# A change to a kernel

A Trainium2 kernel in Tile. Each change is traced through the code before it is run; then its result is given, and at the end why.

## The inputs

From the reference program:

~~~python
kernel_name = 'mk_recurrent_d2_jaxref_r4_5bc175'
~~~

The reference program's inputs, by name, type and shape:

~~~text
L0_attn_x: float32 [4, 1024, 256]
L0_attn_Wz: float32 [256, 256]
L0_attn_bz: float32 [256]
L0_attn_Wh: float32 [256, 256]
L0_attn_bh: float32 [256]
L0_ffn_gate_weight: float32 [16, 256]
L0_ffn_e_bias: float32 [16]
L0_ffn_gate_proj: float32 [16, 128, 256]
L0_ffn_up_proj: float32 [16, 128, 256]
L0_ffn_down_proj: float32 [16, 256, 128]
L1_attn_theta: float32 [16, 16]
L1_attn_W_c: float32 [256, 256]
L1_attn_b_c: float32 [256]
L1_ffn_router_w: float32 [16, 256]
L1_ffn_correction_bias: float32 [16]
L1_ffn_gate_w: float32 [16, 256, 64]
L1_ffn_up_w: float32 [16, 256, 64]
L1_ffn_down_w: float32 [16, 64, 256]
L1_ffn_shared_gate_w: float32 [512, 256]
L1_ffn_shared_up_w: float32 [512, 256]
L1_ffn_shared_down_w: float32 [256, 512]
~~~

## The kernel

This version passes the check below.

~~~python
from contextlib import ExitStack
import concourse.bass as bass
from concourse.bass_types import dram_disjoint_views
import concourse.tile as tile
from concourse import mybir
from concourse.masks import make_identity
from concourse._compat import with_exitstack
F32 = mybir.dt.float32
F16 = mybir.dt.float16
I32 = mybir.dt.int32
AF = mybir.ActivationFunctionType
ALU = mybir.AluOpType
AX = mybir.AxisListType
P = 128
B, S, D = 4, 1024, 256
NT = S // P
KC = D // P
TB = 512
NQ = S // TB
NS = TB // P
XB, GB, RB, QB, OB = 5, 3, 3, 3, 3
E, G = 16, 4
TOPK = 4
GROUPS0 = ((0, 1), (2, 3))
QUAD = 4
UNIT1 = 2 * P
I1 = 64
WE = 3 * D
def slot_tiles(n, unit):
    most = (n * TOPK // unit + E - 1) * unit // P
    return -(-most // QUAD) * QUAD
EPS = 1e-5
BIG = 1e30
TWO_PI_NORMED = (6.28125, 0.0019353071795864769)
TWO_PI_ANY = (6.28125, 0.00193500518798828125, 3.0199159819567e-07)
INV_2PI = 0.15915494309189535
MARK = P / 2 + 0.5
MAGIC = 12582912.0
HALF_PI = 1.5707963267948966
@with_exitstack
def two_layer_kernel(
    ctx: ExitStack,
    tc: tile.TileContext,
    x: bass.AP,
    wzh: bass.AP,
    b_zh: bass.AP,
    r0w: bass.AP,
    r0b: bass.AP,
    w0: bass.AP,
    theta: bass.AP,
    wc: bass.AP,
    bc: bass.AP,
    r1w: bass.AP,
    r1b: bass.AP,
    w1: bass.AP,
    gus1w: bass.AP,
    ds1w: bass.AP,
    out: bass.AP,
):
    nc = tc.nc
    const = ctx.enter_context(tc.tile_pool(name="const", bufs=1))
    wpool = ctx.enter_context(tc.tile_pool(name="wpool", bufs=1))
    xpool = ctx.enter_context(tc.tile_pool(name="xpool", bufs=1))
    work = ctx.enter_context(tc.tile_pool(name="work", bufs=2))
    small = ctx.enter_context(tc.tile_pool(name="small", bufs=2))
    psum = ctx.enter_context(tc.tile_pool(name="psum", bufs=2, space=bass.MemoryType.PSUM))
    def bank(tag, bufs):
        return psum.tile([P, 512], F32, tag=tag, name=tag, bufs=bufs)
    def halves(dram, b):
        return dram[b].rearrange("(c p) d -> p c d", p=P)
    def load_half(dram, b, q, tag="x", bufs=XB):
        t = xpool.tile([P, NS, D], F32, tag=tag, name=f"{tag}_half", bufs=bufs)
        nc.sync.dma_start(out=t, in_=halves(dram, b)[:, q * NS : (q + 1) * NS, :])
        return t
    x1 = nc.dram_tensor("x1", (B, S, D), F32).ap()
    r0w_sb = const.tile([P, KC, E], F32, tag="r0w", name="r0w_sb")
    nc.sync.dma_start(out=r0w_sb, in_=r0w)
    r0b_sb = const.tile([P, E], F32, tag="r0b", name="r0b_sb")
    nc.sync.dma_start(out=r0b_sb, in_=r0b.partition_broadcast(P))
    wzh_sb = const.tile([P, KC, 2 * D], F32, tag="wzh", name="wzh_sb")
    nc.sync.dma_start(out=wzh_sb, in_=wzh)
    bzh_sb = const.tile([P, 2 * KC], F32, tag="bzh", name="bzh_sb")
    nc.sync.dma_start(out=bzh_sb, in_=b_zh)
    th_sb = const.tile([P, KC], F32, tag="theta", name="th_sb")
    nc.sync.dma_start(out=th_sb, in_=theta)
    wc_sb = const.tile([P, KC, D], F32, tag="wc", name="wc_sb")
    nc.sync.dma_start(out=wc_sb, in_=wc)
    bc_sb = const.tile([P, D], F32, tag="bc", name="bc_sb")
    nc.sync.dma_start(out=bc_sb, in_=bc.partition_broadcast(P))
    r1w_sb = const.tile([P, KC, E], F32, tag="r1w", name="r1w_sb")
    nc.sync.dma_start(out=r1w_sb, in_=r1w)
    r1b_sb = const.tile([P, E], F32, tag="r1b", name="r1b_sb")
    nc.sync.dma_start(out=r1b_sb, in_=r1b.partition_broadcast(P))
    ident = const.tile([P, P], F32, tag="ident", name="ident")
    make_identity(nc, ident)
    runs = {}
    for n in (G, E):
        m = const.tile([P, 2 * NT, n], F32, tag=f"run{n}", name=f"run{n}")
        nc.gpsimd.memset(m, 1.0)
        nc.gpsimd.memset(m[:, :, 0:1], 0.0)
        runs[n] = m
    ones = const.tile([P, P], F32, tag="ones", name="ones")
    nc.gpsimd.memset(ones, 1.0)
    before_ = const.tile([P, P], F32, tag="before", name="before_")
    nc.gpsimd.memset(before_, 1.0)
    nc.gpsimd.affine_select(
        out=before_, in_=before_, compare_op=ALU.is_gt, fill=0.0, base=0, pattern=[[1, P]], channel_multiplier=-1
    )
    NU = max(slot_tiles(B * S, UNIT1) * P // UNIT1, *(slot_tiles(len(g) * S, P) for g in GROUPS0))
    count0 = const.tile([P, NU], F32, tag="count0", name="count0")
    nc.gpsimd.iota(count0, [[1, NU]], base=0, channel_multiplier=0, allow_small_or_imprecise_dtypes=True)
    half_pi = const.tile([P, 1], F32, tag="half_pi", name="half_pi")
    nc.gpsimd.memset(half_pi, HALF_PI)
    hb_sb = const.tile([P, 2 * KC], F32, tag="hb", name="hb_sb")
    nc.vector.tensor_scalar(hb_sb, bzh_sb, 0.5, None, ALU.mult)
    b21_sb = const.tile([P, 2 * KC], F32, tag="b21", name="b21_sb")
    nc.vector.tensor_scalar(b21_sb, bzh_sb, 2.0, 1.0, ALU.mult, ALU.add)
    half = const.tile([P, 1], F32, tag="half", name="half")
    nc.gpsimd.memset(half, 0.5)
    def cos_reduced(dst, src, tmp, parts):
        nc.vector.tensor_scalar(tmp, src, INV_2PI, MAGIC, ALU.mult, ALU.add)
        nc.vector.tensor_scalar(tmp, tmp, MAGIC, None, ALU.subtract)
        at = src
        for part in parts:
            nc.vector.scalar_tensor_tensor(dst, tmp, -part, at, ALU.mult, ALU.add)
            at = dst
        nc.vector.scalar_tensor_tensor(dst, dst, -1.0, dst, ALU.mult, ALU.max)
    cth_tmp = const.tile([P, KC], F32, tag="cth_tmp", name="cth_tmp")
    cth = const.tile([P, KC], F32, tag="cth", name="cth")
    cos_reduced(cth, th_sb, cth_tmp, TWO_PI_ANY)
    nc.scalar.activation(cth, cth, AF.Sin, bias=half_pi, scale=-1.0)
    def norms(halves_):
        n = len(halves_) * NS
        mv = small.tile([P, n, 2], F32, tag="mv", name="mv", bufs=1)
        for i, t in enumerate(halves_):
            stats = small.tile([P, NS, 6], F32, tag="stats", name="stats")
            for c in range(NS):
                nc.vector.bn_stats(stats[:, c, :], t[:, c, :])
                nc.vector.bn_aggr(mv[:, i * NS + c, :], stats[:, c, :])
        va = small.tile([P, n], F32, tag="va", name="va", bufs=1)
        nc.vector.tensor_scalar(va, mv[:, :, 1], EPS, None, ALU.add)
        y = small.tile([P, n], F32, tag="rstd", name="rstd")
        nc.scalar.activation(y, va, AF.Sqrt)
        nc.vector.reciprocal(y, y)
        t = small.tile([P, n], F32, tag="newton", name="newton", bufs=1)
        nc.vector.tensor_tensor(t, y, y, ALU.mult)
        nc.vector.tensor_tensor(t, t, va, ALU.mult)
        nc.vector.tensor_scalar(t, t, -0.5, 1.5, ALU.mult, ALU.add)
        nc.vector.tensor_tensor(y, y, t, ALU.mult)
        shift = small.tile([P, n], F32, tag="shift", name="shift")
        nc.vector.scalar_tensor_tensor(shift, mv[:, :, 0], -1.0, y, ALU.mult, ALU.mult)
        return [(shift[:, i * NS : (i + 1) * NS], y[:, i * NS : (i + 1) * NS]) for i in range(len(halves_))]
    def norm_transposed(halves_, stat, tag):
        xnT = work.tile([P, KC, S], F32, tag="xnT", name="xnT", bufs=2)
        for q in range(NQ):
            xn = halves_[q]
            shift, rstd = stat[q]
            for s in range(NS):
                nc.scalar.activation(
                    xn[:, s, :], xn[:, s, :], AF.Identity, bias=shift[:, s : s + 1], scale=rstd[:, s : s + 1]
                )
            for kc in range(KC):
                tp = bank(tag, 2)
                for s in range(NS):
                    nc.tensor.transpose(tp[:, s * P : (s + 1) * P], xn[:, s, kc * P : (kc + 1) * P], ident)
                if kc == 0:
                    nc.vector.tensor_copy(xnT[:, kc, q * TB : (q + 1) * TB], tp)
                else:
                    nc.scalar.copy(xnT[:, kc, q * TB : (q + 1) * TB], tp)
        return xnT
    def chosen(v, least, quota, n):
        nt = v.shape[1]
        shape = [P, nt, n]
        flat = "p t n -> p (t n)"
        gt = small.tile(shape, F32, tag=f"gt{n}", name=f"gt{n}", bufs=1)
        nc.vector.tensor_tensor(gt, v, least.to_broadcast(shape), ALU.is_gt)
        eq = small.tile(shape, F32, tag=f"eq{n}", name=f"eq{n}", bufs=1)
        nc.vector.tensor_tensor(eq, v, least.to_broadcast(shape), ALU.is_equal)
        above = small.tile([P, nt, 1], F32, tag="above", name="above", bufs=1)
        nc.vector.tensor_reduce(above, gt, AX.X, ALU.add)
        place = small.tile(shape, F32, tag=f"place{n}", name=f"place{n}", bufs=1)
        nc.vector.tensor_tensor_scan(
            place.rearrange(flat), runs[n][:, 0:nt, :].rearrange(flat), eq.rearrange(flat), 0.0, ALU.mult, ALU.add
        )
        nc.vector.tensor_tensor(place, place, above.to_broadcast(shape), ALU.add)
        nc.vector.scalar_tensor_tensor(
            eq.rearrange(flat), place.rearrange(flat), float(quota), eq.rearrange(flat), ALU.is_le, ALU.mult
        )
        nc.vector.tensor_tensor(gt, gt, eq, ALU.add)
        return gt
    def two_of_four(v, tag):
        m = v.shape[1] // 4
        tt = nc.vector.tensor_tensor
        pair = v.rearrange("p (n two) -> p n two", two=2)
        hi = small.tile([P, 2 * m], F32, tag=f"hi{tag}", name=f"hi{tag}", bufs=1)
        lo = small.tile([P, 2 * m], F32, tag=f"lo{tag}", name=f"lo{tag}", bufs=1)
        tt(hi, pair[:, :, 0], pair[:, :, 1], ALU.max)
        tt(lo, pair[:, :, 0], pair[:, :, 1], ALU.min)
        hi2 = hi.rearrange("p (n two) -> p n two", two=2)
        lo2 = lo.rearrange("p (n two) -> p n two", two=2)
        first = small.tile([P, m], F32, tag=f"first{tag}", name=f"first{tag}", bufs=1)
        second = small.tile([P, m], F32, tag=f"second{tag}", name=f"second{tag}", bufs=1)
        rest = small.tile([P, m], F32, tag=f"rest{tag}", name=f"rest{tag}", bufs=1)
        tt(first, hi2[:, :, 0], hi2[:, :, 1], ALU.max)
        tt(second, hi2[:, :, 0], hi2[:, :, 1], ALU.min)
        tt(rest, lo2[:, :, 0], lo2[:, :, 1], ALU.max)
        tt(second, second, rest, ALU.max)
        return first, second
    def route(xnTs, rw, rb, masked_low, tag):
        nt = len(xnTs) * NT
        shape = [P, nt, E]
        flat = "p t e -> p (t e)"
        lg = bank(tag, 2)
        for i, xnT in enumerate(xnTs):
            for c in range(NT):
                at = (i * NT + c) * E
                for kc in range(KC):
                    nc.tensor.matmul(
                        lg[:, at : at + E],
                        lhsT=xnT[:, kc, c * P : (c + 1) * P],
                        rhs=rw[:, kc, :],
                        start=(kc == 0),
                        stop=(kc == KC - 1),
                    )
        sc = small.tile(shape, F32, tag="sc", name="sc", bufs=1)
        nc.scalar.activation(sc.rearrange(flat), lg[:, 0 : nt * E], AF.Tanh, scale=0.5)
        nc.vector.tensor_scalar(sc, sc, 0.5, 0.5, ALU.mult, ALU.add)
        sb = small.tile(shape, F32, tag="sb", name="sb", bufs=1)
        nc.vector.tensor_tensor(sb, sc, rb.unsqueeze(1).to_broadcast(shape), ALU.add)
        first, second = two_of_four(sb.rearrange(flat), "e")
        gs = small.tile([P, nt, G], F32, tag="gs", name="gs", bufs=1)
        gflat = "p t g -> p (t g)"
        nc.vector.tensor_tensor(gs.rearrange(gflat), first, second, ALU.add)
        _, least = two_of_four(gs.rearrange(gflat), "g")
        gm = chosen(gs, least.unsqueeze(2), 2, G)
        four = [P, nt, G, E // G]
        grouped = "p t (g k) -> p t g k"
        nc.vector.tensor_tensor(
            sb.rearrange(grouped, g=G), sb.rearrange(grouped, g=G), gm.unsqueeze(3).to_broadcast(four), ALU.mult
        )
        if masked_low:
            pen = small.tile([P, nt, G], F32, tag="pen", name="pen", bufs=1)
            nc.vector.tensor_scalar(pen, gm, BIG, -BIG, ALU.mult, ALU.add)
            nc.vector.tensor_tensor(
                sb.rearrange(grouped, g=G), sb.rearrange(grouped, g=G), pen.unsqueeze(3).to_broadcast(four), ALU.add
            )
        top = small.tile([P, nt, 8], F32, tag="top", name="top", bufs=1)
        for c in range(nt):
            nc.vector.max(top[:, c, :], sb[:, c, :])
        em = chosen(sb, top[:, :, 3:4], 4, E)
        nc.vector.tensor_tensor(sc, sc, em, ALU.mult)
        return em, sc
    def normalized(comb):
        nt = comb.shape[1]
        den = small.tile([P, nt, 1], F32, tag="cden", name="cden", bufs=1)
        nc.vector.tensor_reduce(den, comb, AX.X, ALU.add)
        nc.vector.tensor_scalar(den, den, 2.0, 2e-20, ALU.mult, ALU.add)
        nc.vector.reciprocal(den, den)
        nc.vector.tensor_tensor(comb, comb, den.to_broadcast([P, nt, E]), ALU.mult)
        return comb
    def places(em, g, unit, step):
        nt = em.shape[1]
        nu = slot_tiles(nt * P, unit) * P // unit
        shape = [P, nt, E]
        flat = "p t e -> p (t e)"
        inside = bank("tp", 2)
        nc.tensor.matmul(inside[:, 0 : nt * E], lhsT=before_, rhs=em.rearrange(flat), start=True, stop=True)
        total = bank("tp", 2)
        nc.tensor.matmul(total[:, 0 : nt * E], lhsT=ones, rhs=em.rearrange(flat), start=True, stop=True)
        in_tile = total[:, 0 : nt * E].rearrange("p (t e) -> p t e", e=E)
        tot = small.tile([P, E, nt], F32, tag=f"eq{E}", name="tot", bufs=1)
        nc.vector.tensor_copy(tot.rearrange("p e t -> p t e"), in_tile)
        upto = small.tile([P, E, nt], F32, tag=f"place{E}", name="upto", bufs=1)
        nc.vector.tensor_tensor_scan(
            upto.rearrange("p e t -> p (e t)"),
            ones[:, 0:1].to_broadcast([P, E * nt]),
            tot.rearrange("p e t -> p (e t)"),
            0.0,
            ALU.mult,
            ALU.add,
        )
        ends = small.tile([P, E + 1], F32, tag="ends", name="ends", bufs=1)
        nc.vector.memset(ends[:, 0:1], 0.0)
        nc.vector.tensor_copy(ends[:, 1 : E + 1], upto[:, :, nt - 1])
        tiles = small.tile([P, E], F32, tag="tiles", name="tiles", bufs=1)
        nc.vector.tensor_tensor(tiles, ends[:, 1 : E + 1], ends[:, 0:E], ALU.subtract)
        nc.vector.tensor_scalar(tiles, tiles, 1.0 / unit, 0.5 - 0.5 / unit, ALU.mult, ALU.add)
        nc.vector.tensor_scalar(tiles, tiles, MAGIC, None, ALU.add)
        nc.vector.tensor_scalar(tiles, tiles, MAGIC, None, ALU.subtract)
        last = small.tile([P, E], F32, tag="last", name="last", bufs=1)
        nc.vector.tensor_tensor_scan(last, ones[:, 0:E], tiles, 0.0, ALU.mult, ALU.add)
        base = small.tile([P, E, 1], F32, tag="base", name="base", bufs=1)
        nc.vector.tensor_tensor(base[:, :, 0], last, tiles, ALU.subtract)
        nc.vector.tensor_scalar(base, base, float(unit), MARK, ALU.mult, ALU.add)
        nc.vector.tensor_tensor(base[:, :, 0], base[:, :, 0], ends[:, 0:E], ALU.subtract)
        nc.vector.tensor_tensor(upto, upto, tot, ALU.subtract)
        nc.vector.tensor_tensor(upto, upto, base.to_broadcast([P, E, nt]), ALU.add)
        pos = small.tile(shape, F32, tag=f"eq{E}", name="pos", bufs=1)
        nc.vector.tensor_tensor(
            pos, inside[:, 0 : nt * E].rearrange("p (t e) -> p t e", e=E), upto.rearrange("p e t -> p t e"), ALU.add
        )
        nc.vector.tensor_tensor(em, pos, em, ALU.mult)
        pos = em
        top = small.tile([P, nt, 8], F32, tag="slot", name="slot", bufs=1)
        for c in range(nt):
            nc.vector.max(top[:, c, :], pos[:, c, :])
        mark = top[:, :, 0:TOPK]
        rest = small.tile([P, nt, TOPK], F32, tag="ptile", name="ptile", bufs=1)
        nc.vector.tensor_scalar(rest, mark, 1.0 / P, MAGIC, ALU.mult, ALU.add)
        nc.vector.tensor_scalar(rest, rest, MAGIC, 1.0 - QUAD * P, ALU.subtract, ALU.mult)
        nc.vector.scalar_tensor_tensor(rest, mark, float(QUAD), rest, ALU.mult, ALU.add)
        quad = small.tile([P, nt, TOPK], F32, tag="pin", name="pin", bufs=1)
        nc.vector.tensor_scalar(quad, mark, 1.0 / (QUAD * P), 0.5 / QUAD - 0.75, ALU.mult, ALU.add)
        nc.vector.tensor_scalar(quad, quad, MAGIC, None, ALU.add)
        nc.vector.tensor_scalar(quad, quad, MAGIC, float(QUAD * P - QUAD), ALU.subtract, ALU.mult)
        row = small.tile([P, nt, TOPK], I32, tag=f"row{g}", name="row", bufs=1)
        nc.vector.scalar_tensor_tensor(row, quad, QUAD * P - 1.0 - QUAD * MARK, rest, ALU.add, ALU.add)
        expert = small.tile([1, nu, 1], F32, tag="expert", name="expert", bufs=1)
        for t in range(0, nu, 16):
            n = min(16, nu - t)
            done = small.tile([1, n, E], F32, tag="wide", name="done")
            nc.vector.tensor_tensor(
                done,
                last[0:1, :].unsqueeze(1).to_broadcast([1, n, E]),
                count0[0:1, t : t + n].unsqueeze(2).to_broadcast([1, n, E]),
                ALU.is_le,
            )
            nc.vector.tensor_reduce(expert[:, t : t + n, :], done, AX.X, ALU.add)
        of_unit = small.tile([1, nu], I32, tag=f"of_unit{g}", name="of_unit", bufs=1)
        nc.vector.tensor_scalar(of_unit, expert[:, :, 0], float(E - 1), float(step), ALU.min, ALU.mult)
        return row, top, of_unit
    def weights_by_slot(comb, top, pos, g):
        nt = comb.shape[1]
        w = small.tile([P, nt, TOPK], F32, tag=f"wk{g}", name="wk", bufs=1)
        for i in range(0, nt, NS):
            ts = slice(i, i + NS)
            shape = [P, NS, TOPK, E]
            hit = small.tile(shape, F32, tag="wide", name="hit")
            nc.vector.tensor_tensor(
                hit,
                pos[:, ts, :].unsqueeze(2).to_broadcast(shape),
                top[:, ts, 0:TOPK].unsqueeze(3).to_broadcast(shape),
                ALU.is_equal,
            )
            nc.vector.tensor_tensor(hit, hit, comb[:, ts, :].unsqueeze(2).to_broadcast(shape), ALU.mult)
            nc.vector.tensor_reduce(w[:, ts, :].unsqueeze(3), hit, AX.X, ALU.add)
        return w
    def twice_silu(dst, t, v):
        nc.scalar.activation(t, v, AF.Tanh, scale=0.5)
        nc.vector.scalar_tensor_tensor(dst, t, 1.0, v, ALU.add, ALU.mult)
    def offset(table, engine, u, cache, most):
        if u not in cache:
            n = min(8, table.shape[1] - u)
            _, values = nc.values_load_multi_w_load_instructions(
                table[0:1, u : u + n],
                engines=[engine],
                min_val=0,
                max_val=most,
                skip_runtime_bounds_check_because="the kernel holds it to the last expert's",
            )
            for i, v in enumerate(values):
                cache[u + i] = v
        return cache[u]
    G1 = len(GROUPS0)
    NSLOT = [slot_tiles(len(s) * S, P) for s in GROUPS0] + [slot_tiles(B * S, UNIT1)]
    rows_in = [nc.dram_tensor(f"rows_in{g}", (n * P, D), F32).ap() for g, n in enumerate(NSLOT)]
    rows_out = [nc.dram_tensor(f"rows_out{g}", (n * P, D), F32).ap() for g, n in enumerate(NSLOT)]
    hidden_rows = nc.dram_tensor("hidden_rows", (B, S, D), F32).ap()
    def by_quads(rows):
        return rows.rearrange("(n p i) d -> n p i d", p=P, i=QUAD)
    def gru(xnT, b):
        hT = work.tile([P, KC, S], F32, tag="big_a", name="hT", bufs=2)
        for q in range(NQ):
            cols = slice(q * TB, (q + 1) * TB)
            for c in range(KC):
                pk, pp = bank("mm", 2), bank("mm", 2)
                for ps, c0 in ((pk, c * P), (pp, D + c * P)):
                    for kc in range(KC):
                        nc.tensor.matmul(
                            ps,
                            lhsT=wzh_sb[:, kc, c0 : c0 + P],
                            rhs=xnT[:, kc, cols],
                            start=(kc == 0),
                            stop=(kc == KC - 1),
                        )
                co = work.tile([P, TB], F32, tag="sg", name="co", bufs=4)
                tg = work.tile([P, TB], F32, tag="act", name="tg", bufs=4)
                v1 = work.tile([P, TB], F32, tag="sg", name="v1", bufs=4)
                nc.scalar.activation(co, pk, AF.Tanh, bias=hb_sb[:, c : c + 1], scale=0.5)
                nc.scalar.activation(tg, pp, AF.Tanh, bias=hb_sb[:, KC + c : KC + c + 1], scale=0.5)
                nc.scalar.activation(v1, pp, AF.Identity, bias=b21_sb[:, KC + c : KC + c + 1], scale=2.0)
                nc.scalar.activation(co, co, AF.Identity, bias=half, scale=-0.5)
                nc.vector.scalar_tensor_tensor(tg, tg, 1.0, v1, ALU.add, ALU.max)
                nc.vector.scalar_tensor_tensor(tg, co, 1.0, tg, ALU.subtract, ALU.mult)
                before = -1.0 if q == 0 else hT[:, c, q * TB - 1 : q * TB]
                nc.vector.tensor_tensor_scan(hT[:, c, cols], co, tg, before, ALU.mult, ALU.add)
            hr = work.tile([P, NS, D], F32, tag="o", name="hr", bufs=OB)
            for s0 in range(0, NS, 2):
                tp = bank("tp", 2)
                for s in (s0, s0 + 1):
                    t = q * NS + s
                    for kc in range(KC):
                        at = (s - s0) * D + kc * P
                        nc.tensor.transpose(tp[:, at : at + P], hT[:, kc, t * P : (t + 1) * P], ident)
                nc.scalar.copy(hr[:, s0 : s0 + 2, :].rearrange("p s d -> p (s d)"), tp)
            nc.scalar.dma_start(out=halves(hidden_rows, b)[:, q * NS : (q + 1) * NS, :], in_=hr)
    def dispatch(g, tokens, row):
        n = len(tokens) * NS * TOPK
        views = dram_disjoint_views(rows_in[g], n)
        for i in range(n):
            c, k = divmod(i, TOPK)
            nc.gpsimd.indirect_dma_start(
                out=views[i],
                out_offset=bass.IndirectOffsetOnAxis(ap=row[:, c, k : k + 1], axis=0),
                in_=tokens[c // NS][:, c % NS, :],
                in_offset=None,
            )
    def experts0(g, of_tile):
        ns = of_tile.shape[1]
        per = QUAD // 2
        offsets, loaded, made = {}, {}, {}
        expert = lambda t: offset(of_tile, mybir.EngineType.PE, t, offsets, (E - 1) * WE)
        def turn(j):
            if j % per == 0:
                xs = work.tile([P, QUAD, D], F32, tag="q", name="xs", bufs=QB)
                nc.scalar.dma_start(out=xs, in_=by_quads(rows_in[g])[j // per])
                loaded[j // per] = xs
            xs = loaded[j // per]
            tp = bank("tp", 2)
            for i in range(2):
                for kc in range(KC):
                    at = (i * KC + kc) * P
                    nc.tensor.transpose(
                        tp[:, at : at + P], xs[:, j % per * 2 + i, kc * P : (kc + 1) * P], ident
                    )
            xT = work.tile([P, 2, KC, P], F32, tag="act", name="xT", bufs=4)
            nc.scalar.copy(xT.rearrange("p i k t -> p (i k t)"), tp)
            return xT
        def hidden(j, xT):
            ps = bank("gu", 2)
            for i in range(2):
                off = expert(2 * j + i)
                for kc in range(KC):
                    nc.tensor.matmul(
                        ps[:, i * D : (i + 1) * D],
                        lhsT=xT[:, i, kc, :],
                        rhs=w0_sb[:, bass.ds(off + kc * D, D)],
                        start=(kc == 0),
                        stop=(kc == KC - 1),
                    )
            gu = ps.rearrange("p (i w h) -> p i w h", i=2, w=2)
            sg = work.tile([P, 2, P], F32, tag="sg", name="sg0", bufs=4)
            h = work.tile([P, 2, P], F32, tag="act", name="h0", bufs=4)
            twice_silu(h, sg, gu[:, :, 0, :])
            nc.vector.tensor_tensor(h, h, gu[:, :, 1, :], ALU.mult)
            return h
        def turn_hidden(h):
            tp = bank("tp", 2)
            for i in range(2):
                nc.tensor.transpose(tp[:, i * P : (i + 1) * P], h[:, i, :], ident)
            hT = work.tile([P, 2, P], F32, tag="sg", name="hT0", bufs=4)
            nc.vector.tensor_copy(hT.rearrange("p i t -> p (i t)"), tp[:, 0 : 2 * P])
            return hT
        def down(j, hT):
            ps = bank("acc", 2)
            for i in range(2):
                nc.tensor.matmul(
                    ps[:, i * D : (i + 1) * D],
                    lhsT=hT[:, i, :],
                    rhs=w0_sb[:, bass.ds(expert(2 * j + i) + 2 * D, D)],
                    start=True,
                    stop=True,
                )
            if j % per == 0:
                made[j // per] = work.tile([P, QUAD, D], F32, tag="o", name="o", bufs=OB)
            o = made[j // per]
            to = o[:, j % per * 2 : j % per * 2 + 2, :].rearrange("p i d -> p (i d)")
            if j % per == per - 1:
                nc.scalar.copy(to, ps)
                nc.scalar.dma_start(out=by_quads(rows_out[g])[j // per], in_=o)
            else:
                nc.vector.tensor_copy(to, ps)
        n = ns // 2
        xT, h, hT = {}, {}, {}
        for j in range(-2, n + 1):
            if j + 2 < n:
                xT[j + 2] = turn(j + 2)
            if 0 <= j + 1 < n:
                h[j + 1] = hidden(j + 1, xT.pop(j + 1))
            if 0 <= j < n:
                hT[j] = turn_hidden(h.pop(j))
            if 0 <= j - 1:
                down(j - 1, hT.pop(j - 1))
            yield
    def gathered(r, g, row, c):
        for k in range(TOPK):
            nc.gpsimd.indirect_dma_start(
                out=r[:, k, :],
                out_offset=None,
                in_=rows_out[g],
                in_offset=bass.IndirectOffsetOnAxis(ap=row[:, c, k : k + 1], axis=0),
            )
    def silu_twice_rows(y):
        for s in range(0, NS, 2):
            t = work.tile([P, 2, D], F32, tag="t", name="t", bufs=1)
            twice_silu(y[:, s : s + 2, :], t, y[:, s : s + 2, :])
    def gated0(g, i, b, row, w):
        for q in range(NQ):
            xs = load_half(x, b, q, "g", GB)
            hr = load_half(hidden_rows, b, q, "g", GB)
            y = work.tile([P, NS, D], F32, tag="y", name="y", bufs=2)
            for s in range(NS):
                c = i * NT + q * NS + s
                r = work.tile([P, TOPK, D], F32, tag="r", name="r", bufs=RB)
                gathered(r, g, row, c)
                nc.scalar.activation(y[:, s, :], r[:, 0, :], AF.Identity, scale=w[:, c, 0:1])
                for k in range(1, TOPK):
                    nc.vector.scalar_tensor_tensor(
                        y[:, s, :], r[:, k, :], w[:, c, k : k + 1], y[:, s, :], ALU.mult, ALU.add
                    )
            silu_twice_rows(y)
            nc.vector.scalar_tensor_tensor(y, y, -0.25, hr, ALU.mult, ALU.mult)
            nc.vector.tensor_tensor(xs, xs, y, ALU.add)
            nc.sync.dma_start(out=halves(x1, b)[:, q * NS : (q + 1) * NS, :], in_=xs)
    def prep0(g):
        hs = {b: [load_half(x, b, q) for q in range(NQ)] for b in GROUPS0[g]}
        xnTs = [norm_transposed(hs[b], norms(hs[b]), "tp") for b in GROUPS0[g]]
        em, comb = route(xnTs, r0w_sb, r0b_sb, False, "tp")
        row, top, of_tile = places(em, g, P, WE)
        dispatch(g, [t for b in GROUPS0[g] for t in hs[b]], row)
        return xnTs, row, weights_by_slot(normalized(comb), top, em, g), of_tile
    def cleared(g, part, parts):
        n = NSLOT[g] // QUAD // parts
        a = by_quads(rows_in[g])[part * n : (part + 1) * n].rearrange("n p i d -> p n (i d)")
        nc.sync.dma_start(out=a, in_=zeros.unsqueeze(1).to_broadcast(a.shape))
    def run(steps, extra={}):
        for i, _ in enumerate(steps):
            if i in extra:
                extra[i]()
    normed = nc.dram_tensor("normed", (B, S, D), F32).ap()
    normedT = nc.dram_tensor("normedT", (B, P, KC * S), F32).ap()
    attended = nc.dram_tensor("attended", (B, S, D), F32).ap()
    shared = nc.dram_tensor("shared", (B, S, D), F32).ap()
    em1 = small.tile([P, B * NT, E], F32, tag="em1", name="em1", bufs=1)
    comb1 = small.tile([P, B * NT, E], F32, tag="comb1", name="comb1", bufs=1)
    def route1(b, tag):
        hs = [load_half(x1, b, q) for q in range(NQ)]
        xnT = norm_transposed(hs, norms(hs), tag)
        for q in range(NQ):
            nc.sync.dma_start(out=halves(normed, b)[:, q * NS : (q + 1) * NS, :], in_=hs[q])
        nc.sync.dma_start(out=normedT[b], in_=xnT.rearrange("p k s -> p (k s)"))
        em, comb = route([xnT], r1w_sb, r1b_sb, True, tag)
        ts = slice(b * NT, (b + 1) * NT)
        nc.vector.tensor_copy(em1[:, ts, :], em)
        nc.vector.tensor_copy(comb1[:, ts, :], normalized(comb))
    def dispatch1():
        row, top, of_unit = places(em1, G1, UNIT1, 1)
        halves1 = []
        for b in range(B):
            for q in range(NQ):
                halves1.append(load_half(normed, b, q))
        dispatch(G1, halves1, row)
        return row, weights_by_slot(comb1, top, em1, G1), of_unit
    def prep1(b):
        xnT = work.tile([P, KC, S], F32, tag="xnT", name="xnT", bufs=2)
        nc.sync.dma_start(out=xnT.rearrange("p k s -> p (k s)"), in_=normedT[b])
        projT = work.tile([P, KC, S], F32, tag="big_a", name="projT", bufs=2)
        for q in range(NQ):
            cols = slice(q * TB, (q + 1) * TB)
            k = work.tile([P, KC, TB], F32, tag="o", name="k", bufs=OB)
            pq = projT[:, :, cols]
            cos_reduced(pq, xnT[:, :, cols], k, TWO_PI_NORMED)
            nc.scalar.activation(pq, pq, AF.Sin, bias=half_pi, scale=-1.0)
            for kc in range(KC):
                nc.vector.tensor_scalar(projT[:, kc, cols], projT[:, kc, cols], cth[:, kc : kc + 1], None, ALU.mult)
        val = w1_sb[:, 4:6, :].rearrange("p w (c d) -> p (w c) d", d=D)
        for c in range(0, NT, 2):
            ps = bank("tp", 2)
            for i in range(2):
                for kc in range(KC):
                    nc.tensor.matmul(
                        ps[:, i * D : (i + 1) * D],
                        lhsT=projT[:, kc, (c + i) * P : (c + i + 1) * P],
                        rhs=wc_sb[:, kc, :],
                        start=(kc == 0),
                        stop=(kc == KC - 1),
                    )
            nc.scalar.copy(val[:, c : c + 2, :].rearrange("p c d -> p (c d)"), ps)
        return xnT, projT, val
    def attend(b, projT, val):
        den = small.tile([P, NT, NQ], F32, tag="den", name="den")
        blocks = []
        for q in range(NQ):
            cols = slice(q * TB, (q + 1) * TB)
            av = [bank("acc", 2) for _ in range(NS // 2)]
            def score(t):
                ps = bank("mm", 2)
                for kc in range(KC):
                    nc.tensor.matmul(
                        ps,
                        lhsT=projT[:, kc, t * P : (t + 1) * P],
                        rhs=projT[:, kc, cols],
                        start=(kc == 0),
                        stop=(kc == KC - 1),
                    )
                es = work.tile([P, TB], F32, tag="act", name="es", bufs=4)
                nc.scalar.activation(es, ps, AF.Exp, scale=0.25, accum_out=den[:, t, q : q + 1])
                return es
            def gather(t, es):
                for s in range(NS):
                    nc.tensor.matmul(
                        av[s // 2][:, (s % 2) * D : (s % 2 + 1) * D],
                        lhsT=es[:, s * P : (s + 1) * P],
                        rhs=val[:, t, :],
                        start=(t == 0 and s % 2 == 0),
                        stop=(t == NT - 1),
                        skip_group_check=True,
                    )
            last = None
            for t in range(NT):
                es = score(t)
                if last is not None:
                    gather(*last)
                last = (t, es)
                yield
            gather(*last)
            sv = work.tile([P, NS, D], F32, tag="o", name="sv", bufs=OB)
            for s in range(0, NS, 2):
                to = sv[:, s : s + 2, :].rearrange("p s d -> p (s d)")
                if s == 0:
                    nc.vector.tensor_copy(to, av[s // 2])
                else:
                    nc.scalar.copy(to, av[s // 2])
            blocks.append(sv)
        rden = small.tile([P, NT], F32, tag="rden", name="rden")
        nc.vector.tensor_tensor(rden, den[:, :, 0], den[:, :, 1], ALU.add)
        nc.vector.reciprocal(rden, rden)
        for q in range(NQ):
            for s in range(NS):
                sv = blocks[q][:, s, :]
                c = q * NS + s
                nc.vector.scalar_tensor_tensor(sv, sv, rden[:, c : c + 1], bc_sb, ALU.mult, ALU.add)
            nc.sync.dma_start(out=halves(attended, b)[:, q * NS : (q + 1) * NS, :], in_=blocks[q])
    NSH = 512 // P
    def share(b, xnT):
        for q in range(NQ):
            xr = xnT[:, :, q * TB : (q + 1) * TB]
            ys = [bank("acc", 2) for _ in range(NS // 2)]
            def hidden(j):
                g, u = bank("mm", 2), bank("gu", 2)
                for ps, w in ((g, s1_sb[:, 0]), (u, s1_sb[:, 1])):
                    for kc in range(KC):
                        nc.tensor.matmul(
                            ps,
                            lhsT=w[:, kc, j * P : (j + 1) * P],
                            rhs=xr[:, kc, :],
                            start=(kc == 0),
                            stop=(kc == KC - 1),
                        )
                sg = work.tile([P, TB], F32, tag="sg", name="sg", bufs=4)
                h = work.tile([P, TB], F32, tag="act", name="act", bufs=4)
                twice_silu(h, sg, g)
                nc.vector.tensor_tensor(h, h, u, ALU.mult)
                return h
            def down(j, h):
                for s in range(NS):
                    nc.tensor.matmul(
                        ys[s // 2][:, (s % 2) * D : (s % 2 + 1) * D],
                        lhsT=h[:, s * P : (s + 1) * P],
                        rhs=ds1_sb[:, j, :],
                        start=(j == 0 and s % 2 == 0),
                        stop=(j == NSH - 1),
                        skip_group_check=True,
                    )
            last = None
            for j in range(NSH):
                h = hidden(j)
                if last is not None:
                    down(*last)
                last = (j, h)
                yield
            down(*last)
            o = work.tile([P, NS, D], F32, tag="o", name="ysh", bufs=OB)
            for s in range(0, NS, 2):
                nc.scalar.mul(o[:, s : s + 2, :].rearrange("p s d -> p (s d)"), ys[s // 2], 0.5)
            nc.scalar.dma_start(out=halves(shared, b)[:, q * NS : (q + 1) * NS, :], in_=o)
    def experts1(of_unit):
        nq = NSLOT[G1] // QUAD
        offsets, made = {}, {}
        def fetch(j):
            xs = w1_sb[:, 9 + j % 3, :].rearrange("p (i d) -> p i d", d=D)
            nc.scalar.dma_start(out=xs, in_=by_quads(rows_in[G1])[j])
            we = w1_sb[:, 6 + j % 3, :].rearrange("p (u n) -> p u n", u=2)
            for u in range(2):
                e = offset(of_unit, mybir.EngineType.SP, 2 * j + u, offsets, E - 1)
                nc.sync.dma_start(out=we[:, u, :], in_=w1[bass.ds(e, 1)].rearrange("a p n -> p (a n)"))
            xT = work.tile([P, KC, QUAD * P], F32, tag="q", name="xT1", bufs=QB)
            for u in range(2):
                tp = bank("tp", 2)
                for kc in range(KC):
                    for i in range(2):
                        at = (kc * 2 + i) * P
                        nc.tensor.transpose(tp[:, at : at + P], xs[:, 2 * u + i, kc * P : (kc + 1) * P], ident)
                to = xT[:, :, u * 2 * P : (u + 1) * 2 * P]
                of = tp.rearrange("p (k t) -> p k t", k=KC)
                if u:
                    nc.scalar.copy(to, of)
                else:
                    nc.vector.tensor_copy(to, of)
            return xT, we
        def hidden(xT, we):
            ps = bank("gu", 2)
            for u in range(2):
                cols = slice(u * 2 * P, (u + 1) * 2 * P)
                for kc in range(KC):
                    nc.tensor.matmul(
                        ps[:, cols],
                        lhsT=we[:, u, kc * P : (kc + 1) * P],
                        rhs=xT[:, kc, cols],
                        start=(kc == 0),
                        stop=(kc == KC - 1),
                    )
            t = work.tile([P, QUAD * P], F32, tag="sg", name="t1", bufs=4)
            h = work.tile([P, QUAD * P], F32, tag="act", name="h1", bufs=4)
            twice_silu(h[I1:P, :], t[0:I1, :], ps[0:I1, :])
            nc.vector.tensor_tensor(h[I1:P, :], h[I1:P, :], ps[I1:P, :], ALU.mult)
            return h, we
        def down(j, h, we):
            o = work.tile([P, QUAD, D], F32, tag="o", name="o1", bufs=OB)
            for u in range(2):
                ps = bank("acc", 2)
                for i in range(2):
                    at = (2 * u + i) * P
                    nc.tensor.matmul(
                        ps[:, i * D : (i + 1) * D],
                        lhsT=h[I1:P, at : at + P],
                        rhs=we[I1:P, u, KC * P :],
                        start=True,
                        stop=True,
                    )
                to = o[:, 2 * u : 2 * u + 2, :].rearrange("p i d -> p (i d)")
                if u:
                    nc.scalar.copy(to, ps)
                else:
                    nc.vector.tensor_copy(to, ps)
            nc.scalar.dma_start(out=by_quads(rows_out[G1])[j], in_=o)
        xT, h = {}, {}
        for j in range(-1, nq + 1):
            if j + 1 < nq:
                xT[j + 1] = fetch(j + 1)
            if 0 <= j < nq:
                h[j] = hidden(*xT.pop(j))
            if 0 <= j - 1:
                down(j - 1, *h.pop(j - 1))
            yield
    def gated1(b, row, w):
        for q in range(NQ):
            at = load_half(attended, b, q, "g", GB)
            y = load_half(shared, b, q, "g", GB)
            for s in range(NS):
                c = b * NT + q * NS + s
                r = work.tile([P, TOPK, D], F32, tag="r", name="r", bufs=RB)
                gathered(r, G1, row, c)
                for k in range(TOPK):
                    nc.vector.scalar_tensor_tensor(
                        y[:, s, :], r[:, k, :], w[:, c, k : k + 1], y[:, s, :], ALU.mult, ALU.add
                    )
            silu_twice_rows(y)
            nc.vector.scalar_tensor_tensor(y, y, 0.5, at, ALU.mult, ALU.mult)
            xs = load_half(x1, b, q, "g", GB)
            nc.vector.tensor_tensor(xs, xs, y, ALU.add)
            nc.sync.dma_start(out=halves(out, b)[:, q * NS : (q + 1) * NS, :], in_=xs)
    zeros = work.tile([P, QUAD * D], F32, tag="y", name="zeros", bufs=2)
    nc.gpsimd.memset(zeros, 0.0)
    w0_sb = wpool.tile([P, E * WE], F32, tag="w", name="w0_sb")
    routed = []
    for g in range(G1):
        cleared(g, 0, 1)
        routed.append(prep0(g))
        if g == 0:
            for i in range(4):
                cols = slice(i * 4 * WE, (i + 1) * 4 * WE)
                nc.sync.dma_start(out=w0_sb[:, cols], in_=w0[:, cols])
        for b, xnT in zip(GROUPS0[g], routed[g][0]):
            gru(xnT, b)
    def combine0(b):
        g = next(g for g, bs in enumerate(GROUPS0) if b in bs)
        gated0(g, GROUPS0[g].index(b), b, routed[g][1], routed[g][2])
    run(experts0(0, routed[0][3]), {4 * i: lambda i=i: cleared(G1, i, 10) for i in range(10)})
    combine0(0)
    combine0(1)
    run(experts0(1, routed[1][3]), {16: lambda: route1(0, "mm"), 29: lambda: route1(1, "mm")})
    combine0(2)
    combine0(3)
    w1_sb = wpool.tile([P, 12, KC * 512], F32, tag="w", name="w1_sb")
    s1_sb = w1_sb[:, 0:3, :].rearrange("p w (k n) -> p w k n", k=KC)
    nc.sync.dma_start(out=s1_sb[:, 0:2], in_=gus1w)
    ds1_sb = s1_sb[:, 2].rearrange("p k (a d) -> p (k a) d", d=D)
    nc.sync.dma_start(out=ds1_sb, in_=ds1w)
    xnT, projT, val = prep1(0)
    run(attend(0, projT, val), {12: lambda: route1(2, "tp")})
    run(share(0, xnT))
    route1(3, "tp")
    row, w, of_unit = dispatch1()
    xnT, projT, val = prep1(1)
    run(attend(1, projT, val))
    run(share(1, xnT))
    xnT, projT, val = prep1(2)
    run(attend(2, projT, val))
    run(experts1(of_unit))
    gated1(0, row, w)
    run(share(2, xnT))
    gated1(1, row, w)
    xnT, projT, val = prep1(3)
    run(attend(3, projT, val))
    gated1(2, row, w)
    run(share(3, xnT))
    gated1(3, row, w)
def _rows(a):
    return a.reshape(-1, P, *a.shape[1:]).swapaxes(0, 1)
def _laid_out(i, np):
    L0, L1 = "L0_ffn_", "L1_ffn_"
    gate0, up0, down0 = (i[L0 + n] for n in ("gate_proj", "up_proj", "down_proj"))
    g1, u1, d1 = (i[L1 + n] for n in ("gate_w", "up_w", "down_w"))
    return {
        "x": i["L0_attn_x"],
        "wzh": _rows(np.concatenate([i["L0_attn_Wz"].T, i["L0_attn_Wh"].T], axis=1)),
        "b_zh": np.concatenate([i["L0_attn_bz"].reshape(KC, P), i["L0_attn_bh"].reshape(KC, P)]).T,
        "r0w": _rows(i[L0 + "gate_weight"].T),
        "r0b": i[L0 + "e_bias"],
        "w0": np.concatenate(
            [
                w
                for e in range(E)
                for w in (
                    *(np.concatenate([gate0[e].T[k], up0[e].T[k]], axis=1) for k in (slice(0, P), slice(P, D))),
                    down0[e].T,
                )
            ],
            axis=1,
        ),
        "theta": i["L1_attn_theta"].reshape(KC, P).T,
        "wc": _rows(i["L1_attn_W_c"].T),
        "bc": i["L1_attn_b_c"],
        "r1w": _rows(i[L1 + "router_w"].T),
        "r1b": i[L1 + "correction_bias"],
        "w1": np.stack(
            [
                np.concatenate([g1[e][0:P], u1[e][0:P], g1[e][P:D], u1[e][P:D], np.concatenate([d1[e], d1[e]])], axis=1)
                for e in range(E)
            ]
        ),
        "gus1w": np.stack([_rows(i[L1 + n].T) for n in ("shared_gate_w", "shared_up_w")], axis=1),
        "ds1w": _rows(i[L1 + "shared_down_w"].T),
    }
def kernel(**inputs):
    import numpy as np
    import concourse.bacc as bacc
    from concourse.bass_utils import run_bass_kernel_spmd
    nc = bacc.Bacc("TRN2", target_bir_lowering=False, num_devices=1)
    arrays, args = {}, []
    for name, a in _laid_out({k: np.asarray(v) for k, v in inputs.items()}, np).items():
        a = np.ascontiguousarray(a)
        arrays[f"in_{name}_dram"] = a
        args.append(
            nc.dram_tensor(f"in_{name}_dram", a.shape, mybir.dt.from_np(a.dtype), kind="ExternalInput").ap()
        )
    args.append(nc.dram_tensor("out_dram", (B, S, D), F32, kind="ExternalOutput").ap())
    with tile.TileContext(nc) as tc:
        two_layer_kernel(tc, *args)
    r = run_bass_kernel_spmd(nc, [arrays], core_ids=[0])
    return r.results[0]["out_dram"]
~~~

## The check

Each version is built for the chip and then run in the instruction-level simulator with its race detector on. The run must end, and the outputs must be finite and agree with the reference within bounds. A version can fail by a data race, a semaphore race, a deadlock, NaN or inf, wrong values, a read of memory that it has not written, or a refusal by the build. The simulator fills memory that was never written with NaN and refuses most reads of bytes that still belong to an earlier tile. Tile gives a tile its slot at its first write; tiles of one tag take their slots in the order in which the code first writes them, while other ready work may be reordered; a deadlock over slots is found when the kernel is built. The race detector takes semaphore waits and drains, with what follows from them, as order. Queue order serves between TensorE's matmuls and transposes, except in the row-tile case below; on another engine it does not order a compute instruction's write after an earlier compute instruction's read, whatever the distance. It also counts as data races, when nothing orders them, two engines on one PSUM bank and 32-partition quadrant, reads included; two matmuls from different row tiles of one tiling mode into one bank and quadrant; and two Pool instructions in which different Q7 cores both read or both write the same 16 partitions, the cores being counted from each operand's start partition. A wait on an engine's compute instruction covers its earlier compute instructions. Most reads of SBUF or PSUM bytes last written under another tensor's name are refused, padding included.

## Change 1, to the kernel above

~~~diff
--- before.py
+++ after.py
@@ -69,7 +69,8 @@
     def halves(dram, b):
         return dram[b].rearrange("(c p) d -> p c d", p=P)
     def load_half(dram, b, q, tag="x", bufs=XB):
-        t = xpool.tile([P, NS, D], F32, tag=tag, name=f"{tag}_half", bufs=bufs)
+        pool = work if tag == "r" else xpool
+        t = pool.tile([P, NS, D], F32, tag=tag, name=f"{tag}_half", bufs=bufs)
         nc.sync.dma_start(out=t, in_=halves(dram, b)[:, q * NS : (q + 1) * NS, :])
         return t
     x1 = nc.dram_tensor("x1", (B, S, D), F32).ap()
@@ -258,14 +259,14 @@
         nc.vector.reciprocal(den, den)
         nc.vector.tensor_tensor(comb, comb, den.to_broadcast([P, nt, E]), ALU.mult)
         return comb
-    def places(em, g, unit, step):
+    def places(em, g, unit, step, tag):
         nt = em.shape[1]
         nu = slot_tiles(nt * P, unit) * P // unit
         shape = [P, nt, E]
         flat = "p t e -> p (t e)"
-        inside = bank("tp", 2)
+        inside = bank(tag, 2)
         nc.tensor.matmul(inside[:, 0 : nt * E], lhsT=before_, rhs=em.rearrange(flat), start=True, stop=True)
-        total = bank("tp", 2)
+        total = bank(tag, 2)
         nc.tensor.matmul(total[:, 0 : nt * E], lhsT=ones, rhs=em.rearrange(flat), start=True, stop=True)
         in_tile = total[:, 0 : nt * E].rearrange("p (t e) -> p t e", e=E)
         tot = small.tile([P, E, nt], F32, tag=f"eq{E}", name="tot", bufs=1)
@@ -396,7 +397,7 @@
                 nc.vector.tensor_tensor_scan(hT[:, c, cols], co, tg, before, ALU.mult, ALU.add)
             hr = work.tile([P, NS, D], F32, tag="o", name="hr", bufs=OB)
             for s0 in range(0, NS, 2):
-                tp = bank("tp", 2)
+                tp = bank("mm", 2)
                 for s in (s0, s0 + 1):
                     t = q * NS + s
                     for kc in range(KC):
@@ -522,21 +523,22 @@
             nc.vector.scalar_tensor_tensor(y, y, -0.25, hr, ALU.mult, ALU.mult)
             nc.vector.tensor_tensor(xs, xs, y, ALU.add)
             nc.sync.dma_start(out=halves(x1, b)[:, q * NS : (q + 1) * NS, :], in_=xs)
-    def prep0(g):
-        hs = {b: [load_half(x, b, q) for q in range(NQ)] for b in GROUPS0[g]}
-        xnTs = [norm_transposed(hs[b], norms(hs[b]), "tp") for b in GROUPS0[g]]
-        em, comb = route(xnTs, r0w_sb, r0b_sb, False, "tp")
-        row, top, of_tile = places(em, g, P, WE)
+    def prep0(g, hs):
+        xnTs = [norm_transposed(hs[b], norms(hs[b]), "mm") for b in GROUPS0[g]]
+        em, comb = route(xnTs, r0w_sb, r0b_sb, False, "mm")
+        row, top, of_tile = places(em, g, P, WE, "mm")
         dispatch(g, [t for b in GROUPS0[g] for t in hs[b]], row)
         return xnTs, row, weights_by_slot(normalized(comb), top, em, g), of_tile
     def cleared(g, part, parts):
         n = NSLOT[g] // QUAD // parts
         a = by_quads(rows_in[g])[part * n : (part + 1) * n].rearrange("n p i d -> p n (i d)")
         nc.sync.dma_start(out=a, in_=zeros.unsqueeze(1).to_broadcast(a.shape))
-    def run(steps, extra={}):
-        for i, _ in enumerate(steps):
+    def run(steps, extra={}, until=None):
+        for i, _ in enumerate(steps, 1):
             if i in extra:
                 extra[i]()
+            if i == until:
+                break
     normed = nc.dram_tensor("normed", (B, S, D), F32).ap()
     normedT = nc.dram_tensor("normedT", (B, P, KC * S), F32).ap()
     attended = nc.dram_tensor("attended", (B, S, D), F32).ap()
@@ -554,7 +556,7 @@
         nc.vector.tensor_copy(em1[:, ts, :], em)
         nc.vector.tensor_copy(comb1[:, ts, :], normalized(comb))
     def dispatch1():
-        row, top, of_unit = places(em1, G1, UNIT1, 1)
+        row, top, of_unit = places(em1, G1, UNIT1, 1, "tp")
         halves1 = []
         for b in range(B):
             for q in range(NQ):
@@ -689,7 +691,7 @@
         offsets, made = {}, {}
         def fetch(j):
             xs = w1_sb[:, 9 + j % 3, :].rearrange("p (i d) -> p i d", d=D)
-            nc.scalar.dma_start(out=xs, in_=by_quads(rows_in[G1])[j])
+            nc.sync.dma_start(out=xs, in_=by_quads(rows_in[G1])[j])
             we = w1_sb[:, 6 + j % 3, :].rearrange("p (u n) -> p u n", u=2)
             for u in range(2):
                 e = offset(of_unit, mybir.EngineType.SP, 2 * j + u, offsets, E - 1)
@@ -743,7 +745,7 @@
                     nc.scalar.copy(to, ps)
                 else:
                     nc.vector.tensor_copy(to, ps)
-            nc.scalar.dma_start(out=by_quads(rows_out[G1])[j], in_=o)
+            nc.sync.dma_start(out=by_quads(rows_out[G1])[j], in_=o)
         xT, h = {}, {}
         for j in range(-1, nq + 1):
             if j + 1 < nq:
@@ -773,23 +775,29 @@
     zeros = work.tile([P, QUAD * D], F32, tag="y", name="zeros", bufs=2)
     nc.gpsimd.memset(zeros, 0.0)
     w0_sb = wpool.tile([P, E * WE], F32, tag="w", name="w0_sb")
-    routed = []
-    for g in range(G1):
-        cleared(g, 0, 1)
-        routed.append(prep0(g))
-        if g == 0:
-            for i in range(4):
-                cols = slice(i * 4 * WE, (i + 1) * 4 * WE)
-                nc.sync.dma_start(out=w0_sb[:, cols], in_=w0[:, cols])
-        for b, xnT in zip(GROUPS0[g], routed[g][0]):
-            gru(xnT, b)
+    hs = {b: [load_half(x, b, q) for q in range(NQ)] for b in GROUPS0[0]}
+    cleared(0, 0, 1)
+    routed = [prep0(0, hs)]
+    for b, xnT in zip(GROUPS0[0], routed[0][0]):
+        gru(xnT, b)
+    for b in GROUPS0[1]:
+        hs[b] = [load_half(x, b, q, *(("r", RB) if b == GROUPS0[1][-1] else ())) for q in range(NQ)]
+    for i in range(4):
+        cols = slice(i * 4 * WE, (i + 1) * 4 * WE)
+        nc.sync.dma_start(out=w0_sb[:, cols], in_=w0[:, cols])
+    cleared(1, 0, 1)
+    routed.append(prep0(1, hs))
+    for b, xnT in zip(GROUPS0[1], routed[1][0]):
+        gru(xnT, b)
     def combine0(b):
         g = next(g for g, bs in enumerate(GROUPS0) if b in bs)
         gated0(g, GROUPS0[g].index(b), b, routed[g][1], routed[g][2])
-    run(experts0(0, routed[0][3]), {4 * i: lambda i=i: cleared(G1, i, 10) for i in range(10)})
+    run(experts0(0, routed[0][3]), {4 * i + 1: lambda i=i: cleared(G1, i, 10) for i in range(10)})
     combine0(0)
     combine0(1)
-    run(experts0(1, routed[1][3]), {16: lambda: route1(0, "mm"), 29: lambda: route1(1, "mm")})
+    route1(0, "mm")
+    route1(1, "mm")
+    run(experts0(1, routed[1][3]))
     combine0(2)
     combine0(3)
     w1_sb = wpool.tile([P, 12, KC * 512], F32, tag="w", name="w1_sb")
@@ -798,16 +806,19 @@
     ds1_sb = s1_sb[:, 2].rearrange("p k (a d) -> p (k a) d", d=D)
     nc.sync.dma_start(out=ds1_sb, in_=ds1w)
     xnT, projT, val = prep1(0)
-    run(attend(0, projT, val), {12: lambda: route1(2, "tp")})
-    run(share(0, xnT))
+    route1(2, "tp")
     route1(3, "tp")
     row, w, of_unit = dispatch1()
+    run(attend(0, projT, val))
+    run(share(0, xnT))
     xnT, projT, val = prep1(1)
     run(attend(1, projT, val))
     run(share(1, xnT))
     xnT, projT, val = prep1(2)
-    run(attend(2, projT, val))
+    rest = attend(2, projT, val)
+    run(rest, until=NT)
     run(experts1(of_unit))
+    run(rest)
     gated1(0, row, w)
     run(share(2, xnT))
     gated1(1, row, w)
~~~

### Trace

1. The diff, hunk by hunk.
   - `load_half`: tag "r" now allocates in `work`, any other tag in `xpool`.
   - `places`: gains `tag` for the PSUM banks of `inside` and `total`.
   - `gru`: the `hr` transposes move from bank "tp" to bank "mm".
   - `prep0`: takes `hs` from outside and uses "mm" throughout.
   - `run`: counts yields from 1 and can break at `until`.
   - `dispatch1`: passes "tp".
   - `experts1`: the `xs` load and the `o` store move from scalar to sync.
   - Main sequence, layer 0: loads are hoisted, batch 3's halves go to tag "r", the `w0_sb` loads come later, the clear keys become 4i+1, and `route1(0)` and `route1(1)` move ahead of `experts0(1)`.
   - Main sequence, layer 1: `route1(2)`, `route1(3)` and `dispatch1` come before `attend(0)`; `attend(2)` is split around `experts1` by `run(rest, until=NT)`.

2. Tag "r". The gather tile is `[P, TOPK, D]` = [128,4,256] and the half is `[P, NS, D]` = [128,4,256], both in `work` with `bufs` 3. Sizes match, so nothing grows. Two of the three slots hold batch 3's halves until norms, transposes and `dispatch(1, ...)` have read them. The gather tiles of `gated0` come later in the code and need nothing that a half waits for. Closed.

3. Tag "x", five slots. Batches 0 and 1 take four and batch 2's q=0 takes the fifth. Batch 2's q=1 waits for one of the first four. Those are released by group 0's dispatch, which reads `row` and needs only `rows_in[0]` cleared. `cleared(0, 0, 1)` precedes that load in the code. Does the sync load stand in front of anything dispatch 0 needs? The router weights and the clear are all earlier. Closed.

4. PSUM tags. "tp", "mm", "gu" and "acc" have 2 banks each, 8 in total, which is all there are. In `gru`, `pk` and `pp` take both "mm" slots and are released by three activations. Then the `hr` tile `tp` takes one and is released by `nc.scalar.copy`. No "mm" tile is held open while another of that tag is demanded. In `prep0`, `lg` is read by one activation, and `inside` and `total` fill two slots together with no third in between. Closed.

5. The clears. `NSLOT[0]`: 2048·4/128 + 15 = 79, rounded to 80, so `n` = 40 and `range(-2, 41)` gives 43 yields, numbered 1 to 43. Keys 4i+1 run 1, 5, ..., 37, so all ten fire. `NSLOT[2]` is (64+15)·2 = 158, rounded to 160, or 40 quads, and `parts`=10 gives 4 quads each. All rows of `rows_in[2]` are cleared before `dispatch1`. Group 1's `cleared(1, 0, 1)` precedes `prep0(1, hs)`. `zeros` is still live, holding one of the two "y" slots, and `gated0`'s first `y` takes the other. Closed.

6. Moved `route1` calls. `route1(0)` and `route1(1)` read `x1[0]` and `x1[1]`, stored by `combine0(0)` and `combine0(1)` just above. `route1(2)` and `route1(3)` follow `combine0(2)` and `combine0(3)`. `dispatch1` reads `em1` after all four slices have been written, and `normed` likewise. Values are intact.

7. Tag "xnT", two slots. `prep1(0)`'s `xnT` stays live until `share(0)`, which now comes after `route1(3)`. `route1(2)` takes the other slot and frees it after its `normedT` store and router matmuls, so `route1(3)` can reuse that one if any free slot serves. Slots come from a free pool, so this looks sound.

8. The queue move in `experts1`. Sync now carries `xs`, the weights and the `o` store. The `xs` and `we` regions are slices of `w1_sb`, cycled by `j % 3`, and are tracked by Tile. Reads of `rows_out[G1]` by Pool gathers wait on the stores' semaphores. The Trainium skill's DMA page says SP and ACT are both HWDGE onto the same engines, so legality is unchanged. Closed.

9. The split. Where exactly does `run(rest, until=NT)` stop? `NT` = 8. In `attend`, q=0 makes `av` = two "acc" tiles.
   - t=0: `score(0)`, no gather, yield 1.
   - t=1: `score(1)`, `gather(0)`, yield 2; this first writes both `av` tiles.
   - t=4: `score(4)`, `gather(3)`, yield 5.
   - t=7: `score(7)`, `gather(6)`, yield 8, `i == until`, break.

   `rest` still refers to the generator, so it is suspended and not finished. Not yet issued are `gather(*last)` for t=7, and the `sv` copies `nc.vector.tensor_copy(to, av[s // 2])` and `nc.scalar.copy(to, av[s // 2])`.

10. What do the paused tiles hold? `av[0]` and `av[1]` fill both "acc" slots, since `bank("acc", 2)` has only two. Their last readers are the `sv` copies, which the code writes after all of `run(experts1(of_unit))`.

11. `experts1` in between. `nq` = 160/4 = 40. At j=-1 it fetches 0. At j=0 it fetches 1 and computes `hidden(0)` in "gu". At j=1 `down(0, ...)` calls `ps = bank("acc", 2)` and writes it with a matmul. That first write needs an "acc" slot, so an `av` tile must be released first.

12. Can the scheduler pull the release forward? `gather(7)` is possible: `es` is live in "act" and `av` has its slots. The release also needs the copy into `sv`, a tile of tag "o" with 3 slots. The code writes forty `o1` tiles of tag "o" before `sv`, and tiles of one tag get their first writes in code order. So `sv`'s first write stands behind `o1` of j=0. `o1`'s first write is the copy of `ps` from `down(0, ...)`, which needs the "acc" slot.

13. The cycle: `ps` of `down(0)` waits for `av[0]` to be released; that waits for the copy to `sv`; that waits behind `o1`(0) in tag "o"; and that reads `ps`. No reordering of ready work opens it. A stop one yield later would be past the `sv` copies, with q=1's `av` still unwritten. The count from 1 together with `until=NT` stops short of that.

14. Weighing. Layer 0 and the routing moves trace clean, with the "xnT" slot as a mild doubt of the same kind. The slot cycle at `down(0)` holds on every schedule and appears when the kernel is built, before any simulated value or race could. The expected result is a deadlock over the "acc" and "o" slots.

Verdict before the run: it deadlocks (chance of passing: 4 in 100).

### Result

The version deadlocked.

~~~text
DeadlockException: Deadlock detected!
Tile g_half_8565 (needed by I-8566, InstDMACopy from kernel.py::74) is waiting for a slot of tag 'g' of pool 'xpool' (bufs=3); all of that tag's slots are held by g_half_8482, g_half_8484, g_half_8561.
Tile acc_6861 (needed by I-6862, InstMatmult from kernel.py::736) is waiting for a slot of tag 'acc' (without tag= or offset=, a tile's tag is its name) of pool 'psum' (bufs=2); all of that tag's slots are held by acc_6705, acc_6706.
Tile xT1_6998 (needed by I-7004, InstTensorCopy from kernel.py::711) is waiting for a slot of tag 'q' of pool 'work' (bufs=3); all of that tag's slots are held by xT1_6873, xT1_6926, xT1_6962.
Tile tp_7035 (needed by I-7036, InstMatmult from kernel.py::705) is waiting for a slot of tag 'tp' (without tag= or offset=, a tile's tag is its name) of pool 'psum' (bufs=2); all of that tag's slots are held by tp_6999, tp_7005.
Tile mm_8408 (needed by I-8409, InstMatmult from kernel.py::601) is waiting for a slot of tag 'mm' (without tag= or offset=, a tile's tag is its name) of pool 'psum' (bufs=2); all of that tag's slots are held by mm_8394, mm_8399.
If the tiles on a line above must be live at the same time, raise bufs= for their tag or give some of them another tag.
  line 880, in kernel: with tile.TileContext(nc) as tc:
~~~

## Trying a fix

Step 13 found it: `acc_6861`, needed by matmul I-6862 at line 736, is `ps` of `down(0)`; holders `acc_6705` and `acc_6706` are the two paused `av` tiles. The `q`, `tp`, `mm` and `g` lines look consequent. The pause must fall after the `sv` copies: yield 9, not 8.

~~~diff
--- before.py
+++ after.py
@@ -817,5 +817,5 @@
     xnT, projT, val = prep1(2)
     rest = attend(2, projT, val)
-    run(rest, until=NT)
+    run(rest, until=NT + 1)
     run(experts1(of_unit))
     run(rest)
~~~

Yield 9 comes after `gather(7)`, both `sv` copies and `score(0)` of q=1, while the new `av` tiles are still unwritten, so `experts1` gets both "acc" slots. Across the pause one `sv` holds one of three "o" slots and one `es` one of four "act" slots; two and three remain, enough for `o1` and `h1`. A race or value fault that the failed build hid is the remaining risk, and it looks small. Chance of passing: 88 in 100.

The patched version passed the check.

The run confirms that the slot ring is gone and that no second build or simulator fault was hidden; the patched version was not run on a chip. The patch cures the fault for the check and keeps the split, giving up only that q=0's tail and q=1's `score(0)` are now written before `experts1`. "The pause must fall after the `sv` copies" is too strong: another tag for `sv` would also break the ring, untested. The hunks were not tested singly.

## Why change 1 failed

The deciding rule is the one stated with the check, that tiles of one tag get their first writes in code order. It keeps the `sv` copies behind the forty `o1` tiles, and the code's two "acc" slots close the ring. Before the change, `run(attend(2, projT, val))` finished before `experts1`, so no `av` tile was live there.

On a chip. The build stops while the instructions are being ordered, so no program exists and nothing reaches a chip.

The trace in hindsight. The verdict before the run was right, and steps 9 to 13 decided it. Recounted, yield 8 is t=7, `nq` is 160/4 = 40, and `experts0` yields 43 times.

Step 4's "No "mm" tile is held open while another of that tag is demanded" is too wide: in `gru`, `pk` is held while `pp` is demanded, though its release does not need `pp`, and in `places` under "mm", `inside` is held until `pos` is computed, which needs `tot`, read from `total`. In each, one tile is held while a second is demanded, and two slots suffice.

Step 7's open doubt, "this looks sound", is settled as to building and checking: the patched version keeps the same `route1` order and passed.

To carry over. When a generator is paused and other work is put in between, list the tiles live at the exact yield, then check that their releasing readers do not write a tile of a tag whose earlier tiles the inserted work must fill from those same slots.
